# A change to a kernel

A Trainium2 kernel in raw Bass. Each change is traced through the code before it is run; then its result is given, and at the end why.

## The inputs

From the reference program:

~~~python
kernel_name = 'mk_cond_seq_d2_seqx_r8_5b48ae'
~~~

The reference program's inputs, by name, type and shape:

~~~text
x: float32 [32, 128, 128]
cond_1024: float32 [32, 128]
mask_BxSxSx11_ik0: int32 [32, 128, 128, 11]
L0_cond_W_mod: float32 [128, 768]
L0_cond_b_mod: float32 [768]
L0_cond_W_qkv: float32 [128, 3072]
L0_cond_W_out: float32 [1024, 128]
L0_cond_b_out: float32 [128]
L0_cond_W1: float32 [128, 512]
L0_cond_b1: float32 [512]
L0_cond_W2: float32 [512, 128]
L0_cond_b2: float32 [128]
L1_cond_W_self: float32 [128, 256]
L1_cond_b_self: float32 [128]
L1_cond_w_bias: float32 [11]
L1_cond_b_bias: float32 []
L1_cond_Wq: float32 [2, 128, 128]
L1_cond_bq: float32 [2, 128]
L1_cond_Wk: float32 [2, 128, 128]
L1_cond_bk: float32 [2, 128]
L1_cond_Wout: float32 [2, 16, 8, 128]
L1_cond_bout: float32 [2, 128]
~~~

## The kernel

This version passes the check below. Parts that the changes do not touch are left out, as marked.

~~~python
import numpy as np
import concourse.bass as bass
from concourse import mybir
from contextlib import ExitStack
B, T, D = 32, 128, 128
PAIRS = B // 2
HEADS, DH = 16, 64
INNER = HEADS * DH
CHUNKS = INNER // 128
MLP = 512
MCH = MLP // 128
EPS = 1e-5
QSCALE = DH ** -0.5
# ... lines 14 to 20 left out
ROWCH = B * NG // 128
# ... lines 22 to 32 left out
        self.parts = parts
class Step:
    def __init__(self, half, par):
        self.half, self.par, self.n = half, par, half * 2 + par
def zero_wait(eng, s, value):
    if not isinstance(value, int) or value > 0:
        eng.wait_ge(s, value)
KEPT = 12
def setup_phase(nc, g, a, ctx):
    def sb(name, shape, dt=F32):
        return ctx.enter_context(nc.sbuf_tensor(name, shape, dt))
    def sem(name):
        return ctx.enter_context(nc.semaphore(name))
    cT = sb("cT_sb", [128, B])
    sigT = sb("sigT", [128, B])
    siluT = sb("siluT", [128, B])
    w_mod = sb("w_mod_sb", [128, 6, 128])
    b_modT = sb("b_modT_sb", [128, 6])
    b2T = sb("b2T_sb", [128, 1])
    b_outT = sb("b_outT_sb", [128, 1])
# ... lines 53 to 65 stand in the diff
    small_loaded = sem("small_loaded")
    b_modT_loaded = sem("b_modT_loaded")
    rows_stored = sem("rows_stored")
    sig_exp = sem("sig_exp")
    silu_steps = sem("silu_steps")
    cols_ready = sem("cols_ready")
    rows_ready = sem("rows_ready")
    cols_saved = sem("cols_saved")
    hi_ready = sem("hi_ready")
# ... lines 75 to 92 stand in the diff
                (g.gqk_w[:], a["gqkT"]), (g.gqk_b[:], a["gbT"]), (g.gout_w[:], a["w_goutT"]),
                (g.b_self[:], a["b_self"].partition_broadcast(128)),
                (g.b_selfT[:], a["b_self"].rearrange("(p o) -> p o", o=1)),
                (g.b_gout[:], a["b_gout"].partition_broadcast(128)),
                (g.w_bias[:], a["w_bias"].partition_broadcast(128)),
                (g.b_bias[:], a["b_bias"].partition_broadcast(128)),
                (g.blockmask[:], a["blockmask"])]
        assert len(kept) == KEPT
        for dst, src in kept:
            sp.dma_start(dst, src).then_inc(g.kept_loaded, 16)
    def gpsimd(pool):
        pool.memset(g.ident[:], 0.0).then_inc(ident_steps, 1)
        pool.wait_ge(ident_steps, 1)
        pool.affine_select(out=g.ident[:], in_=g.ident[:], compare_op=ALU.not_equal, fill=1.0, base=0,
                           pattern=[[-1, 128]], channel_multiplier=1).then_inc(ident_steps, 1)
        small = [(b2T[:], a["b2T"]), (b_outT[:], a["b_out"].rearrange("(p o) -> p o", o=1))]
        for dst, src in small:
            pool.dma_start(dst, src).then_inc(small_loaded, 16)
    def store_rows(pool):
        pool.wait_ge(g.row_steps, 1)
        pool.dma_start(g.rows_d, rows[:]).then_inc(rows_stored, 16)
    def wait_rows(sp):
        sp.wait_ge(rows_stored, 16)
# ... lines 116 to 126 stand in the diff
        dve.wait_ge(sig_exp, 1)
        dve.tensor_scalar(sigT[:], sigT[:], 1.0, None, ALU.add).then_inc(silu_steps, 1)
        dve.wait_ge(silu_steps, 1)
        dve.reciprocal(siluT[:], sigT[:]).then_inc(silu_steps, 1)
# ... lines 131 to 140 stand in the diff
        dve.wait_ge(cols_saved, 1)
    def save_rows(dve):
        dve.wait_ge(small_loaded, 16 * 2)
        dve.wait_ge(cols_saved, 2)
        dve.tensor_scalar(g.modT[:, :, 5], g.modT[:, :, 4], b2T[:], None, ALU.mult)
        dve.tensor_scalar(g.modT[:, :, 7], g.modT[:, :, 6], b_outT[:], None, ALU.mult).then_inc(g.gate_cols_made, 1)
        dve.wait_ge(rows_ready, 1)
        dve.tensor_copy(rows[:], row_ps).then_inc(g.row_steps, 1)
    def split(dve, k):
        n = ORDER[k]
        cols = slice(n * SPLIT, (n + 1) * SPLIT)
        dve.wait_ge(hi_ready, k + 1)
        dve.scalar_tensor_tensor(out=g.wq_lo[:, cols], in0=w_raw[:, cols],
                                 scalar=QSCALE if n < 2 else 1.0,
                                 in1=g.wq_hi[:, cols].bitcast(F32),
                                 op0=ALU.mult, op1=ALU.subtract).then_inc(g.part_split[k], 1)
    def split_keys(pool):
        cols = slice(ORDER[1] * SPLIT, (ORDER[1] + 1) * SPLIT)
        pool.wait_ge(hi_ready, 2)
        pool.tensor_tensor(g.wq_lo[:, cols], w_raw[:, cols], g.wq_hi[:, cols].bitcast(F32),
                           ALU.subtract).then_inc(g.part_split[1], 1)
    def split_w1(dve):
        dve.wait_ge(hi_ready, PARTS + 1)
        dve.tensor_tensor(g.w1_lo[:], w1_raw[:], g.w1_hi[:].bitcast(F32), ALU.subtract).then_inc(g.w1_split, 1)
    def multiply_identity(pe, count):
        for n in range(count):
            pe.matmul(g.bank[2][:, 0:128], g.ident[:], g.ident[:], start=True, stop=True)
    def tensor(pe):
# ... lines 169 to 191 stand in the diff
    TS = T // PAIRS
    CELLS = BM + ROWCH * TS
    raw = g.early[:, 0:CELLS * L].bitcast(I32).rearrange("p (r l) -> p r l", l=L)
    val = g.early[:, CELLS * L:2 * CELLS * L].rearrange("p (r l) -> p r l", l=L)
    off = g.early[:, 0:PAIRS * BM]
    cells_loaded = sem("e_cells_loaded")
    cells_cast = sem("e_cells_cast")
    cells_summed = sem("e_cells_summed")
    cells_weighted = sem("e_cells_weighted")
    labels_summed = sem("e_labels_summed")
    sums_turned = sem("e_sums_turned")
    off_made = sem("e_off_made")
    adj_p = g.adj.rearrange("(i b) t m l -> i b t m l", b=2)
    MAIN = 16
    REST = NG - MAIN
    LOADS = 1 + ROWCH
    def sums_of(i, which):
        at = bass.ds(i * TS, TS) if not isinstance(i, int) else slice(i * TS, i * TS + TS)
        return g.sums[:, which].rearrange("p (j t) -> p j t", j=CELLS // TS)[:, :, at]
    def load(sp, i):
        toks = bass.ds(i * TS, TS) if not isinstance(i, int) else slice(i * TS, i * TS + TS)
# ... lines 213 to 218 left out
    def cast(act, i):
        act.wait_ge(cells_loaded, i * (16 * LOADS) + 16 * LOADS)
        zero_wait(act, labels_summed, i)
        act.activation(val, raw, ACT.Copy).then_inc(cells_cast, 1)
# ... lines 223 to 234 left out
    def turn_sums(pe, which):
        pe.wait_ge(labels_summed, PAIRS)
        for c in range(ROWCH):
            last = pe.transpose(g.bank[which][:, c * T:c * T + T],
                                g.sums[:, which, PAIRS * BM + c * T:PAIRS * BM + c * T + T], g.ident[:])
        last.then_inc(sums_turned, 1)
    def make_bias(dve):
        first = slice(0, PAIRS * BM)
# ... lines 243 to 249 left out
    def make_turned_bias(dve):
        first = slice(0, PAIRS * BM)
        by_row = lambda t, m: t.rearrange("p (r m) -> p r m", m=m)
        from_rows = lambda bank: [(by_row(bank[:, 0:4 * T], MAIN), slice(0, MAIN)),
                                  (by_row(bank[:, 4 * T:5 * T], REST), slice(MAIN, NG))]
        dve.wait_ge(g.edges_made, 1)
        dve.wait_ge(sums_turned, 1)
        for src, at in from_rows(g.bank[0]):
# ... lines 258 to 261 left out
        for src, at in from_rows(g.bank[1]):
# ... lines 263 to 266 left out
    return Programs(load=load, wait_raw_free=wait_raw_free, cast=cast, sum_cells=sum_cells, weigh=weigh, sum_labels=sum_labels,
                    turn_sums=turn_sums, make_bias=make_bias,
                    make_turned_bias=make_turned_bias)
def attention_phase(nc, g, ctx, setup, ffn, graph, edges):
    def sb(name, shape, dt=F32):
        return ctx.enter_context(nc.sbuf_tensor(name, shape, dt))
    def sem(name):
        return ctx.enter_context(nc.semaphore(name))
# ... lines 275 to 286 left out
    qk = g.wide[:].rearrange("p (c w b t) -> p c w b t", c=CHUNKS, w=2, b=2)
# ... lines 288 to 296 left out
    s_ps = [g.bank[n][:].rearrange("p (e j k) -> p e j k", e=2, j=4) for n in range(2)]
    t_ps = [g.bank[2][:, 512 * n:512 * n + 512] for n in range(2)]
    proj_ps = [g.bank[3][:, 512 * n:512 * n + 512] for n in range(2)]
# ... lines 300 to 327 left out
    V1, XT, OUT, QK0, QK1, V0 = ((14, 1), 2, 3, (4, 5, 6, 7), (8, 9, 11, 12), (10, 13))
# ... lines 329 to 335 left out
    def task_count(i, k):
        if not isinstance(i, int):
# ... lines 338 to 344 left out
    def more(i, k):
        return not isinstance(i, int) or 0 <= i + k < PAIRS
    LAST = PAIRS - 1
    def run_bodies(eng, body, last_body):
        body(0)
        body(1)
        with eng.Fori(2, PAIRS - 2) as i:
            body(i)
        body(PAIRS - 2)
        last_body()
    def load_x(eng, i):
        eng.dma_start(x_in[:], g.x_p[i]).then_inc(x_loaded, 16)
    def load_residual(eng, i):
        eng.dma_start(x_res[:], g.x_p[i]).then_inc(residual_loaded, 16)
    def sync(sp):
        def body(i):
            if more(i, 2):
                sp.wait_ge(xhat_ready, i * 2 + 4)
                load_x(sp, i + 2)
            if more(i, -1):
                wait_saved(sp, i, OUT)
                sp.dma_start(g.x1_p[i - 1], x1[:]).then_inc(x1_stored, 16)
                load_residual(sp, i)
# ... lines 368 to 375 stand in the diff
        setup.parts["wait_rows"](sp)
        load_residual(sp, 0)
        for k in range(6):
            sp.wait_ge(g.part_split[k], 1)
        edges.parts["load"](sp, 0)
        def last_body():
            ffn.parts["load_first"](sp)
            body(LAST)
        run_bodies(sp, body, last_body)
    def gpsimd(pool):
        def rstd_of(i):
            pool.wait_ge(ln_stats_made, i * 4 + 4)
            pool.tensor_tensor(rstd[:], meanvar[:, :, 1], ln_const[:, 0], ALU.add).then_inc(ln_var_eps, 1)
            pool.wait_ge(ln_var_eps, i + 1)
            pool.tensor_tensor(rstd[:], rstd[:], ln_const[:, 1], ALU.pow).then_inc(ln_rstd_made, 1)
        def normalise(i, unit):
            par = unit % 2
            pool.wait_ge(rsum_ready, i * 4 + (unit + 1))
            for grp in range(2):
                heads = slice(4 * grp, 4 * grp + 4)
# ... lines 396 to 398 left out
        def body(i):
            normalise(i, 1)
            normalise(i, 2)
            if isinstance(i, int) and i == 0:
# ... lines 403 to 409 left out
        setup.gpsimd(pool)
# ... lines 411 to 414 left out
        setup.parts["split_keys"](pool)
        graph.parts["mask_values"](pool)
        rstd_of(1)
        setup.parts["store_rows"](pool)
# ... lines 419 to 427 left out
    def tensor(pe):
# ... lines 429 to 434 left out
        def project_qk(i, k, parts=(None, None)):
            c = (QK0 + QK1).index(k)
            wait_bank(pe, i, k)
            for which in range(2):
                dst = proj_ps[k % 2][:, which * 256:which * 256 + 256]
                cols = slice(which * INNER + c * 128, which * INNER + c * 128 + 128)
                if parts[which] is not None:
                    setup.parts["wait_high"](pe, parts[which] + 1)
                pe.matmul(dst, g.wq_hi[:, cols], xT_hi[:], start=True, stop=False)
                pe.matmul(dst, g.wq_hi[:, cols], xT_lo[:], start=False, stop=False)
                if parts[which] is not None:
                    pe.wait_ge(g.part_split[parts[which]], 1)
                last = pe.matmul(dst, g.wq_lo[:, cols], xT_hi[:], start=False, stop=True)
            last.then_inc(proj_full[k % 2], 1)
        def project_v(i, k, half, b):
            wait_bank(pe, i, k)
            cols = slice(2 * INNER + half * 512, 2 * INNER + half * 512 + 512)
            toks = slice(b * T, b * T + T)
            dst = proj_ps[k % 2]
            pe.matmul(dst, xT_hi[:, toks], g.wq_hi[:, cols], start=True, stop=False)
            pe.matmul(dst, xT_hi[:, toks], g.wq_lo[:, cols], start=False, stop=False)
            pe.matmul(dst, xT_lo[:, toks], g.wq_hi[:, cols], start=False,
                      stop=True).then_inc(proj_full[k % 2], 1)
        def scores(i, unit, qk_body, qk_tasks):
# ... lines 459 to 462 left out
            for j in range(4):
                for e in range(2):
                    rows = slice(64 * e, 64 * e + 64)
                    c = 4 * half + j
                    last = pe.matmul(s_ps[par][:, e, j, :], qk[rows, c, 0, b, :], qk[rows, c, 1, b, :],
# ... lines 468 to 473 left out
            for m in range(4):
                last = pe.transpose(t_ps[grp][:, m * T:m * T + T], p[:, par, 4 * grp + m, :], g.ident[:])
            last.then_inc(turn_full[grp], 1)
        def probs_v(i, unit):
            half, b = unit // 2, unit % 2
            if half:
                wait_saved(pe, i - 1 + b, V1[b])
            else:
                wait_saved(pe, i - 1, V0[b])
            pe.wait_ge(turn_saved[0], i * 8 + (2 * unit + 2))
            pe.wait_ge(turn_saved[1], i * 4 + (unit + 2))
            for j in range(4):
                for e in range(2):
                    head = 8 * half + 2 * j + e
                    last = pe.matmul(t_ps[0][64 * e:64 * e + 64, j * T:j * T + T],
                                     v[:, b, head * DH:head * DH + DH], pT[:, 2 * j + e, :],
                                     start=True, stop=True)
            last.then_inc(turn_full[0], 1)
        def project_out(i):
# ... lines 493 to 499 stand in the diff
            dst = proj_ps[1][:, 0:2 * T]
            for c in range(CHUNKS):
                if c % 4 == 0 and isinstance(i, int) and i == PAIRS:
                    pe.wait_ge(turn_saved[0], LAST * 8 + 1 + WEIGHTED[1 if c == 0 else 3])
                hi, lo = (t[:, c].rearrange("p b t -> p (b t)") for t in (oT_hi, oT_lo))
                pe.matmul(dst, g.w_out_hi[:, c, :], hi, start=(c == 0), stop=False)
                pe.matmul(dst, g.w_out_hi[:, c, :], lo, start=False, stop=False)
                last = pe.matmul(dst, g.w_out_lo[:, c, :], hi, start=False, stop=(c == CHUNKS - 1))
            last.then_inc(proj_full[1], 1)
        def turn_back(i):
            pe.wait_ge(gated, i)
            for b in range(2):
                last = pe.transpose(proj_ps[1][:, (2 + b) * T:(3 + b) * T], gatedT[:, b, :], g.ident[:])
            last.then_inc(turned_back, 1)
        def body(i):
            nxt = more(i, 1)
            scores(i, 2, i - 1, QK1)
            project_v(i, V1[1], 1, 1)
            turn_p(i, 0, 0)
# ... lines 519 to 526 left out
            scores(i, 3, i - 1, QK1)
            if nxt:
                pe.wait_ge(xT_split, i * 2 + 4)
                project_qk(i, QK0[0])
            turn_p(i, 1, 0)
            turn_p(i, 1, 1)
            if nxt:
                for k in QK0[1:]:
                    project_qk(i, k)
            probs_v(i, 1)
            if nxt:
                project_qk(i, QK1[0])
                scores(i, 4, i, QK0)
            turn_p(i, 2, 0)
            turn_p(i, 2, 1)
            if nxt:
                project_qk(i, QK1[1])
                project_v(i, V0[0], 0, 0)
            probs_v(i, 2)
            if nxt:
                scores(i, 5, i, QK0)
                project_qk(i, QK1[2])
            turn_p(i, 3, 0)
            turn_p(i, 3, 1)
            if nxt:
                project_qk(i, QK1[3])
                project_v(i, V0[1], 0, 1)
# ... lines 554 to 569 left out
        def last_probs_v(unit):
            half, b = unit // 2, unit % 2
            if half:
                wait_saved(pe, LAST - 1 + b, V1[b])
            else:
                wait_saved(pe, LAST - 1, V0[b])
            pe.wait_ge(turn_saved[0], LAST * 8 + 1 + TURNED[unit])
            pe.wait_ge(turn_saved[1], LAST * 4 + (unit + 2))
            for j in range(4):
                for e in range(2):
                    head = 8 * half + 2 * j + e
                    last = pe.matmul(last_ps[unit % 2][64 * e:64 * e + 64, j * T:j * T + T],
                                     v[:, b, head * DH:head * DH + DH], last_pT[unit % 2][:, 2 * j + e, :],
                                     start=True, stop=True)
            last.then_inc(turn_full[0], 1)
        def last_body():
            scores(LAST, 2, LAST - 1, QK1)
            project_v(LAST, V1[1], 1, 1)
            turn_last(0, 0)
            turn_last(0, 1)
            scores(LAST, 3, LAST - 1, QK1)
# ... lines 591 to 596 stand in the diff
            turn_back(LAST)
            last_probs_v(1)
            turn_last(2, 0)
            turn_last(2, 1)
            turn_last(3, 0)
            turn_last(3, 1)
            last_probs_v(2)
            last_probs_v(3)
        setup.tensor(pe)
        turn_x(-1)
        setup.parts["stay_awake"](pe)
        pe.wait_ge(xT_split, 2)
# ... lines 609 to 628 stand in the diff
    def scalar(act):
        def save(i, k, dst):
            act.wait_ge(proj_full[k % 2], task_count(i, k))
            act.activation(dst, proj_ps[k % 2], ACT.Copy).then_inc(proj_saved[k % 2], 1)
        def save_qk(i, k):
            c = (QK0 + QK1).index(k)
            save(i, k, qk[:, c].rearrange("p w b t -> p (w b t)"))
        def save_v(i, k, half, b):
            save(i, k, v[:, b, half * 512:half * 512 + 512])
        def save_turned(i, unit):
            act.wait_ge(turn_full[1], i * 4 + (unit + 1))
            act.activation(pT[:, 4:8, :].rearrange("p m t -> p (m t)"), t_ps[1], ACT.Copy).then_inc(turn_saved[1], 1)
        def exps(i, unit, first, count):
            par = unit % 2
            if first == 0:
                act.wait_ge(max_ready, i * 4 + (unit + 1))
            for m in range(first, first + count):
                j, e = m // 2, m % 2
                act.activation(p[:, par, m, :], s_ps[par][:, e, j, :], ACT.Exp,
                               bias=neg_max[:, par, 4 * e + j:4 * e + j + 1],
                               accum_out=p_sum[:, par, m:m + 1]).then_inc(exp_done, 1)
        def body(i):
            nxt = more(i, 1)
            save_v(i, V1[1], 1, 1)
            save_turned(i, 0)
            exps(i, 2, 0, 8)
# ... lines 655 to 660 stand in the diff
            save_turned(i, 1)
            if nxt:
                save_qk(i, QK0[1])
            exps(i, 3, 0, 2)
            if nxt:
                save_qk(i, QK0[2])
            exps(i, 3, 2, 2)
            if nxt:
                save_qk(i, QK0[3])
            exps(i, 3, 4, 4)
            if nxt:
                save_qk(i, QK1[0])
            save_turned(i, 2)
            if nxt:
                save_qk(i, QK1[1])
                exps(i, 4, 0, 4)
                save_v(i, V0[0], 0, 0)
                exps(i, 4, 4, 4)
                save_qk(i, QK1[2])
            save_turned(i, 3)
            if nxt:
                save_qk(i, QK1[3])
                exps(i, 5, 0, 4)
                save_v(i, V0[1], 0, 1)
                exps(i, 5, 4, 4)
                save_v(i, V1[0], 1, 0)
        def last_body():
            save_v(LAST, V1[1], 1, 1)
            act.wait_ge(turn_full[1], LAST * 4 + 1)
            exps(LAST, 2, 0, 8)
            act.wait_ge(turn_full[1], LAST * 4 + 2)
            exps(LAST, 3, 0, 8)
            edges.parts["cast"](act, LAST)
            ffn.parts["load_gelu"](act)
            save_turned(LAST, 2)
            act.wait_ge(turn_full[1], LAST * 4 + 4)
            act.activation(last_pT[1][:, 4:8, :].rearrange("p m t -> p (m t)"), t_ps[1],
                           ACT.Copy).then_inc(turn_saved[1], 1)
            for unit in (2, 3):
                half, b = unit // 2, unit % 2
                act.wait_ge(turn_full[0], LAST * 8 + WEIGHTED[unit])
                act.activation(oT_hi[:, 4 * half:4 * half + 4, b, :],
                               last_ps[unit % 2].rearrange("p (c t) -> p c t", c=4),
# ... lines 704 to 710 stand in the diff
        exps(0, 1, 0, 8)
        save_v(-1, V1[0], 1, 0)
        run_bodies(act, body, last_body)
    def vector(dve):
        def ln_moments(i):
            dve.wait_ge(x_loaded, i * 16 + 16)
            for b in range(2):
                dve.bn_stats(stats[:, b, :], x_in[:, b, :]).then_inc(ln_stats_made, 1)
        def ln_aggregate():
            for b in range(2):
                dve.bn_aggr(meanvar[:, b, :], stats[:, b, :]).then_inc(ln_stats_made, 1)
        def ln_apply(i):
            dve.wait_ge(ln_rstd_made, i + 1)
            for b in range(2):
                dve.tensor_scalar(xhat[:, b, :], x_in[:, b, :], meanvar[:, b, 0:1], rstd[:, b:b + 1],
                                  ALU.subtract, ALU.mult).then_inc(xhat_ready, 1)
        def modulate(i):
            dve.tensor_copy(shsc[:], g.modT[:, bass.ds(i * 2 + 2, 2), 0:2]
                            if not isinstance(i, int) else g.modT[:, 2 * i + 2:2 * i + 4, 0:2]
                            ).then_inc(shsc_ready, 1)
# ... lines 731 to 741 left out
        def row_max(i, unit):
            par = unit % 2
            dve.wait_ge(scores_ready, i * 4 + (unit + 1))
            dve.tensor_reduce(out=neg_max[:, par, :].rearrange("p (e j) -> p e j", e=2), in_=s_ps[par],
                              op=ALU.max, axis=AX.X, negate=True).then_inc(max_ready, 1)
# ... lines 747 to 762 left out
        def split_w_out():
            dve.wait_ge(w_out_high, 1)
            dve.tensor_tensor(g.w_out_lo[:], g.w_out_raw, g.w_out_hi[:].bitcast(F32),
                              ALU.subtract).then_inc(w_out_split, 1)
        def gate(i):
            dve.tensor_copy(gate_cols[:], g.modT[:, bass.ds(i * 2 - 2, 2), 6:8]
                            if not isinstance(i, int) else g.modT[:, 2 * i - 2:2 * i, 6:8]
# ... lines 770 to 772 left out
            for b in range(2):
                last = dve.tensor_scalar(gatedT[:, b, :], proj_ps[1][:, b * T:b * T + T], gate_cols[:, b, 0:1],
                                         gate_cols[:, b, 1:2], ALU.mult, ALU.add)
            last.then_inc(gated, 1)
        def residual(i):
            dve.wait_ge(residual_loaded, i * 16)
            if not isinstance(i, int) or i > 1:
                dve.wait_ge(x1_stored, (i - 1) * 16)
            dve.wait_ge(turned_back, i)
            flat = lambda t: t[:].rearrange("p b f -> p (b f)")
            dve.tensor_tensor(flat(x1), proj_ps[1][:, 2 * T:4 * T], flat(x_res), ALU.add).then_inc(proj_saved[1], 1)
        def body(i):
            nxt, second_next = more(i, 1), more(i, 2)
            row_max(i, 2)
            invert_sums(i, 1)
            save_turned(i, 0)
            if nxt:
                modulate(i)
            if more(i, -1):
                gate(i)
# ... lines 793 to 801 stand in the diff
            edges.parts["sum_cells"](dve, i)
            save_oT(i, 1)
            if second_next:
                ln_moments(i + 2)
            invert_sums(i, 3)
            if nxt:
                row_max(i, 4)
            if second_next:
                dve.wait_ge(ln_stats_made, i * 4 + 10)
            save_turned(i, 2)
            if second_next:
                ln_aggregate()
            edges.parts["sum_labels"](dve, i)
            save_oT(i, 2)
            if nxt:
                row_max(i, 5)
                invert_sums(i, 4)
            save_turned(i, 3)
# ... lines 820 to 825 stand in the diff
            dve.tensor_copy(last_pT[unit % 2][:, 4 * grp:4 * grp + 4, :].rearrange("p m t -> p (m t)"),
                            t_ps[1] if grp else last_ps[unit % 2]).then_inc(turn_saved[grp], 1)
        def save_last_oT(unit):
            half, b = unit // 2, unit % 2
            src = last_ps[unit % 2].rearrange("p (c t) -> p c t", c=4)
            hi = oT_hi[:, 4 * half:4 * half + 4, b, :]
            if unit < 2:
                dve.wait_ge(turn_full[0], LAST * 8 + WEIGHTED[unit])
                dve.tensor_copy(hi, src).then_inc(oT_high, 1)
            dve.wait_ge(oT_high, LAST * 4 + (unit + 1))
            dve.tensor_tensor(oT_lo[:, 4 * half:4 * half + 4, b, :], src, hi.bitcast(F32),
                              ALU.subtract).then_inc(turn_saved[0], 1)
        def last_body():
            invert_sums(LAST, 1)
            ffn.parts["moments_first"](dve)
            row_max(LAST, 2)
            save_last(0, 0)
            save_last(0, 1)
            row_max(LAST, 3)
            save_last(1, 0)
            save_last(1, 1)
            invert_sums(LAST, 2)
            ffn.parts["normalise_first"](dve)
            invert_sums(LAST, 3)
            gate(LAST)
            save_last_oT(0)
            residual(LAST)
            save_last_oT(1)
            save_last(2, 0)
            save_last(3, 0)
            edges.parts["sum_cells"](dve, LAST)
            save_last_oT(2)
            save_last_oT(3)
            ffn.parts["split_first"](dve)
            gate(PAIRS)
            residual(PAIRS)
        for n in range(2):
            dve.memset(neg_max[:], 0.0).then_inc(turn_saved[n], 1)
            dve.wait_ge(turn_saved[n], 1)
        def save_first(k, dst):
# ... lines 866 to 897 stand in the diff
        sp.dma_start(g.x1_p[PAIRS - 1], x1[:]).then_inc(x1_stored, 16)
    return Programs(sync=sync, gpsimd=gpsimd, tensor=tensor, scalar=scalar, vector=vector,
                    store_last_x1=store_last_x1)
def step_from(s, k):
    return Step(s.half + (s.par + k) // 2, (s.par + k) % 2)
def more(s, k):
    return not isinstance(s.n, int) or 0 <= s.n + k < PAIRS
def at(s, n):
    return isinstance(s.n, int) and s.n == n
def ffn_phase(nc, g, ctx, graph, edges):
    def sb(name, shape, dt=F32):
        return ctx.enter_context(nc.sbuf_tensor(name, shape, dt))
    def sem(name):
        return ctx.enter_context(nc.semaphore(name))
    def sems(name):
        return [sem(f"{name}{n}") for n in range(2)]
    x_in = sb("f_x_in", [128, 2, 2, D])
    x_res = sb("f_x_res", [128, 2, 2, D])
    x2 = sb("f_x2", [128, 2, 2, D])
# ... lines 917 to 930 left out
    hid_ps = [g.bank[n][:].rearrange("p (c t) -> p c t", c=MCH) for n in range(2)]
    first_turn_ps, next_turn_ps = g.bank[0][:, 0:2 * T], g.bank[2][:, 0:2 * T]
    back_ps = g.bank[2][:, 512:512 + 2 * D]
    out_ps = [g.bank[3][:, 512 * n:512 * n + 2 * T] for n in range(2)]
# ... lines 935 to 965 left out
    def sync(sp, store_last_x1=None, first=False):
        def load_x(s):
            sp.dma_start(x_in[:, s.par], g.x1_p[s.n]).then_inc(x_loaded[s.par], 16)
        def body(s):
            if more(s, 4):
# ... lines 971 to 973 left out
                load_x(step_from(s, 4))
        if first:
            sp.wait_ge(g.x1_stored, 2 * 16)
            load_x(Step(0, 0))
            load_x(Step(0, 1))
# ... lines 979 to 982 left out
        run_bodies(sp, body, start=-1)
    def gpsimd(pool, part=None):
# ... lines 985 to 1003 left out
        if part == "second":
            rstd_of(Step(0, 1))
            return
        if part == "first":
# ... lines 1008 to 1016 left out
        begin = graph.parts["pool_steps"](pool)
# ... lines 1018 to 1024 left out
    def tensor(pe, first=False):
# ... lines 1026 to 1031 left out
        def hidden(s, first):
            if first == 0:
                pe.wait_ge(xT_split, s.n * 2 + 2)
            for c in range(first, first + 2):
                dst, cols = hid_ps[s.par][:, c, :], slice(c * 128, c * 128 + 128)
                pe.matmul(dst, g.w1_hi[:, cols], xT_hi[:], start=True, stop=False)
                pe.matmul(dst, g.w1_hi[:, cols], xT_lo[:], start=False, stop=False)
                last = pe.matmul(dst, g.w1_lo[:, cols], xT_hi[:], start=False, stop=True)
# ... lines 1040 to 1068 left out
        begin = graph.parts["tensor_steps"](pe)
# ... lines 1070 to 1101 left out
    def scalar(act, first=False):
# ... lines 1103 to 1107 left out
        def modulate(s):
# ... lines 1109 to 1111 left out
            for b in range(2):
                last = act.activation(xT[:, b, :], turn_ps(s)[:, b * T:b * T + T], ACT.Identity,
                                      scale=mod_cols[:, s.par, b, 3:4], bias=mod_cols[:, s.par, b, 2:3])
            last.then_inc(modulated, 1)
        def gate(s):
# ... lines 1117 to 1119 left out
            for b in range(2):
                last = act.activation(gatedT[:, b, :], out_ps[s.par][:, b * T:b * T + T], ACT.Identity,
                                      scale=gate_cols[:, s.par, b, 4:5], bias=gate_cols[:, s.par, b, 5:6])
# ... lines 1123 to 1137 left out
        begin = graph.parts["scalar_steps"](act)
# ... lines 1139 to 1156 left out
    def vector(dve, part=None):
# ... lines 1158 to 1170 left out
        def copy_cols(dst, s, ready):
            at = bass.ds(s.n * 2, 2) if not isinstance(s.n, int) else slice(2 * s.n, 2 * s.n + 2)
            dve.tensor_copy(dst[:, s.par], g.modT[:, at, :]).then_inc(ready, 1)
        def split(s):
# ... lines 1175 to 1186 left out
        def sum_rows(s):
            at = bass.ds(s.n * 2, 2) if not isinstance(s.n, int) else slice(2 * s.n, 2 * s.n + 2)
            dve.wait_ge(x2_ready, s.n + 1)
            dve.reduce_sum(g.nonzero[:, at], x2[:, s.par], AX.X).then_inc(g.rows_summed, 1)
        def test_rows(s):
            at = bass.ds(s.n * 2, 2) if not isinstance(s.n, int) else slice(2 * s.n, 2 * s.n + 2)
            dve.wait_ge(g.rows_summed, s.n + 1)
            dve.tensor_scalar(g.nonzero[:, at], g.nonzero[:, at], 0.0, None, ALU.not_equal).then_inc(g.rows_tested, 1)
        def body(s):
# ... lines 1196 to 1203 left out
            if more(s, 1):
                split(step_from(s, 1))
# ... lines 1206 to 1215 left out
        if part == "moments":
            moments(Step(0, 0))
            return
        if part == "normalise":
# ... lines 1220 to 1223 left out
        if part == "split":
            split(Step(0, 0))
# ... lines 1226 to 1229 left out
        begin = graph.parts["vector_steps"](dve)
# ... lines 1231 to 1240 left out
        begin.row_max(pair(0), 0)
# ... lines 1242 to 1248 left out
    return Programs(sync=sync, gpsimd=gpsimd, tensor=tensor, scalar=scalar, vector=vector,
# ... lines 1250 to 1252 left out
                    split_first=lambda dve: vector(dve, "split"), moments_first=lambda dve: vector(dve, "moments"),
                    normalise_first=lambda dve: vector(dve, "normalise"),
                    load_gelu=lambda act: load_table(act, ACT.Gelu, tables_loaded))
def graph_phase(nc, g, ctx, edges):
    def sb(name, shape, dt=F32):
        return ctx.enter_context(nc.sbuf_tensor(name, shape, dt))
    def sem(name):
        return ctx.enter_context(nc.semaphore(name))
    def sems(name):
        return [sem(f"{name}{n}") for n in range(2)]
    HC = 128 // NG
    KC = HC * NG
    GCH = -(-GH // HC)
    HM = GH * NG
# ... lines 1267 to 1290 left out
    aff_ps = [g.bank[n][:].rearrange("p (s c) -> p s c", s=2)[:, :, 0:HM]
              .rearrange("p s (d h m) -> p s d h m", d=2, h=GH // 2) for n in range(2)]
    wT_ps = [g.bank[3][:, 0:GCH * T], g.bank[2][:, 512:512 + GCH * T]]
    first_k_ps, next_k_ps = g.bank[2][:, 768:768 + 2 * BM], g.bank[3][:, GCH * T:GCH * T + 2 * BM]
    turns_ps = g.bank[2][:, 0:512]
    vo_ps = g.bank[3][:, 512:1024]
# ... lines 1297 to 1337 left out
    def bias_at(s, b):
        at = s.n * BM + b * NG
        return slice(at, at + NG) if isinstance(s.n, int) else bass.ds(at, NG)
    def mask_values(pool):
# ... lines 1342 to 1344 left out
        for c in range(GCH):
            heads = min(HC, GH - c * HC)
            part = v_mask[:, c * HC:c * HC + heads, :]
            for base, mult, step_h in ((0, 1, -NG), (NG - 1, -1, NG)):
                pool.affine_select(out=part, in_=part, compare_op=ALU.is_ge, fill=0.0, base=base,
# ... lines 1350 to 1353 left out
    def set_constants(dve):
# ... lines 1355 to 1438 left out
    def tensor(pe, steps=False):
# ... lines 1440 to 1447 left out
        def self_features(s):
            pe.wait_ge(xT_saved, s.n + 1)
            zero_wait(pe, q_saved, s.n)
            for b in range(2):
                last = pe.matmul(turns_ps[:, b * D:b * D + D], xT[:, b * T:b * T + T], g.w_self[:, 0, :],
# ... lines 1453 to 1478 left out
        def affinity(s, b):
# ... lines 1480 to 1483 left out
            for d in range(2):
                for half in range(2):
                    rows = slice(64 * half, 64 * half + 64)
# ... lines 1487 to 1501 left out
        def weights_v(s, b):
            pe.wait_ge(v_saved, unit_count(s, b))
            for d in range(2):
                pe.wait_ge(wT_saved[d], unit_count(s, b))
                for c in range(GCH):
                    rows = min(KC, HM - c * KC)
                    heads = slice(c * HC, c * HC + rows // NG)
# ... lines 1509 to 1540 left out
        if steps:
# ... lines 1542 to 1544 left out
            begin.wait_keys = lambda count: pe.wait_ge(k_saved, count)
            return begin
        run_bodies(pe, body)
    def scalar(act, steps=False):
        def save_xT(s):
            act.wait_ge(xT_full, s.n + 1)
            act.activation(xT[:], turns_ps[:, 0:2 * T], ACT.Copy).then_inc(xT_saved, 1)
# ... lines 1552 to 1556 left out
        def copy_keys(s):
            act.wait_ge(selfT_saved, s.n + 1)
            zero_wait(act, v_full, unit_count(step_from(s, -2), 1))
            act.activation(kvT6[:, s.par], selfT[:, :, 0:NG].unsqueeze(2).broadcast_to([128, 2, HC, NG]),
                           ACT.Copy).then_inc(kv6_ready, 1)
        def save_q(s):
            act.wait_ge(q_full, s.n + 1)
            for d in range(2):
                last = act.activation(qT[:, d].rearrange("p b t -> p (b t)"), turns_ps[:, d * 2 * T:d * 2 * T + 2 * T],
                                      ACT.Identity, bias=q_bias[:, d:d + 1], scale=GSCALE)
# ... lines 1567 to 1581 left out
        def save_wT(s, b):
            for d in range(2):
                act.wait_ge(wT_full[d], unit_count(s, b))
                full_rows = HM // KC
                act.activation(wT[:, d, 0:full_rows, :].rearrange("p c t -> p (c t)"),
                               wT_ps[d][0:KC, 0:full_rows * T], ACT.Copy)
                rest = HM - full_rows * KC
                act.activation(wT[0:rest, d, full_rows, :], wT_ps[d][0:rest, full_rows * T:GCH * T],
                               ACT.Copy).then_inc(wT_saved[d], 1)
# ... lines 1591 to 1616 left out
    def vector(dve, steps=False):
        def nonzero_row(s, b):
            at = s.n * 2 + b
            return g.nonzero[:, at:at + 1] if isinstance(at, int) else g.nonzero[:, bass.ds(at, 1)]
# ... lines 1621 to 1643 left out
        def row_max(s, b):
            dve.wait_ge(biased, unit_count(s, b))
            dve.reduce_max(by_head(w_max[:, b]), by_half(aff_ps[b]), AX.X).then_inc(max_ready, 1)
# ... lines 1647 to 1660 left out
        def body(s):
            here, nxt, second = more(s, 0), more(s, 1), more(s, 2)
            if here:
                add_bias(s, 1)
                row_max(s, 1)
# ... lines 1666 to 1676 left out
            if nxt:
                add_bias(step_from(s, 1), 0)
                row_max(step_from(s, 1), 0)
# ... lines 1680 to 1683 left out
        if steps:
            begin = Kept()
            begin.save_self, begin.add_bias, begin.row_max = save_self, add_bias, row_max
# ... lines 1687 to 1689 left out
    return Programs(sync=sync, gpsimd=gpsimd, tensor=tensor, scalar=scalar, vector=vector, mask_values=mask_values,
                    set_constants=set_constants,
                    pool_steps=lambda pool: gpsimd(pool, True), tensor_steps=lambda pe: tensor(pe, True),
                    scalar_steps=lambda act: scalar(act, True), vector_steps=lambda dve: vector(dve, True))
def build(nc, a):
    with ExitStack() as ctx:
        def sb(name, shape, dt=F32):
            return ctx.enter_context(nc.sbuf_tensor(name, shape, dt))
        g = Kept()
        g.rows_d = nc.dram_tensor("rows_scratch", (B, D), F32, kind="Internal").ap()
        x1_d = nc.dram_tensor("x1_scratch", (B, T, D), F32, kind="Internal").ap()
        x2_d = nc.dram_tensor("x2_scratch", (B, T, D), F32, kind="Internal").ap()
# ... lines 1702 to 1707 left out
        g.modT = sb("modT", [128, B, COLS])
        g.wq_hi = sb("w_qkv_hi", [128, 3 * INNER], F32R)
# ... lines 1710 to 1721 left out
        g.w_self = sb("w_self_sb", [128, 2, D])
        g.b_selfT = sb("b_selfT_sb", [128, 1])
        g.nonzero = sb("nonzero_rows", [128, B])
# ... lines 1725 to 1735 left out
        g.row_steps = ctx.enter_context(nc.semaphore("row_steps"))
        g.part_split = [ctx.enter_context(nc.semaphore(f"part_split{k}")) for k in range(3 * INNER // 512)]
        g.w1_split = ctx.enter_context(nc.semaphore("w1_split"))
# ... lines 1739 to 1744 left out
        g.bank = [ctx.enter_context(nc.psum_tensor(f"banks{n}", [128, 1024], F32)) for n in range(4)]
        setup = setup_phase(nc, g, a, ctx)
        edges = edge_phase(nc, g, ctx)
        graph = graph_phase(nc, g, ctx, edges)
        ffn = ffn_phase(nc, g, ctx, graph, edges)
        attention = attention_phase(nc, g, ctx, setup, ffn, graph, edges)
        with nc.Block() as block:
            @block.sync
            def _(sp):
                attention.sync(sp)
                ffn.sync(sp, attention.parts["store_last_x1"])
                graph.sync(sp)
            @block.gpsimd
            def _(pool):
                attention.gpsimd(pool)
                ffn.gpsimd(pool)
                graph.gpsimd(pool)
            @block.tensor
            def _(pe):
                attention.tensor(pe)
                ffn.tensor(pe)
                graph.tensor(pe)
            @block.scalar
            def _(act):
                attention.scalar(act)
                ffn.scalar(act)
                graph.scalar(act)
            @block.vector
            def _(dve):
                attention.vector(dve)
                ffn.vector(dve)
                graph.vector(dve)
def kernel(**inputs):
# ... lines 1778 to 1785 left out
    laid = {
        "x": t["x"], "cT": t["cond_1024"].T, "mask": t["mask_BxSxSx11_ik0"],
        "w_mod": t["L0_cond_W_mod"], "b_mod": t["L0_cond_b_mod"],
        "b_modT": t["L0_cond_b_mod"].reshape(6, D).T,
# ... lines 1790 to 1792 left out
        "w_selfT": t["L1_cond_W_self"].T, "b_self": t["L1_cond_b_self"],
# ... lines 1794 to 1805 left out
    a["out"] = nc.dram_tensor("out_0", (B, T, D), F32, kind="ExternalOutput").ap()
# ... lines 1807 to 1809 left out
~~~

## The check

Each version is built for the chip and then run in the instruction-level simulator with its race detector on. The run must end, and the outputs must be finite and agree with the reference within bounds. A version can fail by a data race, a semaphore race, a deadlock, NaN or inf, wrong values, a read of memory that it has not written, or a refusal by the build. The simulator fills memory that was never written with NaN and refuses most reads of bytes that still belong to an earlier tile.

## Change 1, to the kernel above

~~~diff
--- before.py
+++ after.py
@@ -53,13 +53,14 @@
     w_raw = g.early[:, 0:3 * INNER]
     w1_raw = sb("w1_raw", [128, MLP])
     rows = sb("rows_sb", [B, 128])
-    col_ps = g.bank[0][:, 0:6 * B].rearrange("p (j b) -> p j b", j=6)
-    row_ps = g.bank[1][0:B, 0:128]
+    first_col_ps = g.bank[0][:, 0:2 * B].rearrange("p (j b) -> p j b", j=2)
+    rest_col_ps = g.bank[2][:, 512:512 + 4 * B].rearrange("p (j b) -> p j b", j=4)
+    row_ps = g.bank[2][0:B, 640:768]
     SPLIT = 512
     PARTS = 3 * INNER // SPLIT
     ORDER = (0, 2, 1, 3, 4, 5)
     cond_loaded = sem("cond_loaded")
-    wmod_loaded = sem("wmod_loaded")
+    wmod_loaded = [sem(f"wmod_loaded{n}") for n in range(2)]
     wself_loaded = sem("wself_loaded")
     wqkv_loaded = [sem(f"wqkv_loaded{n}") for n in range(PARTS)]
     w1_loaded = sem("w1_loaded")
@@ -75,18 +76,22 @@
     ident_steps = sem("ident_steps")
     COL_OF = (0, 1, 3, 4, 5, 2)
     COL_AT = (0, 1, 2, 3, 4, 6)
-    WARM, AWAKE = 10, 6
+    FIRST = 2
+    WARM, AWAKE = 6, 6
+    def col_ps(n):
+        return first_col_ps[:, n, :] if n < FIRST else rest_col_ps[:, n - FIRST, :]
     def load_condition(sp):
         sp.dma_start(cT[:], a["cT"]).then_inc(cond_loaded, 16)
     def sync(sp):
-        sp.dma_start(w_mod[:], a["w_mod"].rearrange("p (j f) -> p j f", j=6)).then_inc(wmod_loaded, 16)
+        w_mod_d = a["w_mod"].rearrange("p (j f) -> p j f", j=6)
+        sp.dma_start(w_mod[:, 0:FIRST], w_mod_d[:, 0:FIRST]).then_inc(wmod_loaded[0], 16)
         sp.dma_start(b_modT[:], a["b_modT"]).then_inc(b_modT_loaded, 16)
         for n in ORDER:
             sp.dma_start(w_raw[:, n * SPLIT:(n + 1) * SPLIT],
                          a["w_qkv"][:, n * SPLIT:(n + 1) * SPLIT]).then_inc(wqkv_loaded[n], 16)
-            if n == ORDER[2]:
-                sp.dma_start(g.w_self[:],
-                             a["w_selfT"].rearrange("(j p) f -> p j f", j=2)).then_inc(wself_loaded, 16)
+        sp.dma_start(w_mod[:, FIRST:], w_mod_d[:, FIRST:]).then_inc(wmod_loaded[1], 16)
+        sp.dma_start(g.w_self[:],
+                     a["w_selfT"].rearrange("(j p) f -> p j f", j=2)).then_inc(wself_loaded, 16)
         sp.dma_start(w1_raw[:], a["w1"]).then_inc(w1_loaded, 16)
         kept = [(g.w_out_raw, a["w_out"].rearrange("(c p) f -> p c f", c=CHUNKS)),
                 (g.b1T[:], a["b1T"]), (g.w2[:], a["w2"].rearrange("(c p) f -> p c f", c=MCH)),
@@ -116,11 +121,15 @@
     def scalar(act):
         act.wait_ge(cond_loaded, 16)
         act.activation(sigT[:], cT[:], ACT.Exp, scale=-1.0).then_inc(sig_exp, 1)
-        for n in ORDER:
-            act.wait_ge(wqkv_loaded[n], 16)
-            cols = slice(n * SPLIT, (n + 1) * SPLIT)
-            act.activation(g.wq_hi[:, cols], w_raw[:, cols], ACT.Copy,
-                           scale=QSCALE if n < 2 else 1.0).then_inc(hi_ready, 1)
+        for k in range(4):
+            cast(act, k)
+    def cast(act, k):
+        n = ORDER[k]
+        act.wait_ge(wqkv_loaded[n], 16)
+        cols = slice(n * SPLIT, (n + 1) * SPLIT)
+        act.activation(g.wq_hi[:, cols], w_raw[:, cols], ACT.Copy,
+                       scale=QSCALE if n < 2 else 1.0).then_inc(hi_ready, 1)
+    def cast_w1(act):
         act.wait_ge(w1_loaded, 16)
         act.activation(g.w1_hi[:], w1_raw[:], ACT.Copy).then_inc(hi_ready, 1)
     def make_silu(dve):
@@ -131,10 +140,10 @@
         dve.wait_ge(silu_steps, 2)
         dve.tensor_tensor(siluT[:], siluT[:], cT[:], ALU.mult).then_inc(silu_steps, 1)
     def save_columns(dve, part):
-        dve.wait_ge(cols_ready, 1)
+        dve.wait_ge(cols_ready, 1 if part.start == 0 else 2)
         dve.wait_ge(b_modT_loaded, 16)
         for n, j in list(enumerate(COL_OF))[part]:
-            last = dve.tensor_scalar(g.modT[:, :, COL_AT[n]], col_ps[:, n, :], b_modT[:, j:j + 1],
+            last = dve.tensor_scalar(g.modT[:, :, COL_AT[n]], col_ps(n), b_modT[:, j:j + 1],
                                      float(n in (1, 3)), ALU.add, ALU.add)
         last.then_inc(cols_saved, 1)
     def wait_first_columns(dve):
@@ -169,23 +178,26 @@
         pe.wait_ge(ident_steps, 2)
         multiply_identity(pe, WARM)
         pe.wait_ge(silu_steps, 3)
-        pe.wait_ge(wmod_loaded, 16)
-        for n, j in enumerate(COL_OF):
-            last = pe.matmul(col_ps[:, n, :], w_mod[:, j, :], siluT[:], start=True, stop=True)
+        make_columns(pe, 0)
+    def make_columns(pe, rest):
+        pe.wait_ge(wmod_loaded[rest], 16)
+        for n, j in list(enumerate(COL_OF))[FIRST:] if rest else list(enumerate(COL_OF))[:FIRST]:
+            last = pe.matmul(col_ps(n), w_mod[:, j, :], siluT[:], start=True, stop=True)
         last.then_inc(cols_ready, 1)
     def make_rows(pe):
         pe.wait_ge(wself_loaded, 16)
         pe.matmul(row_ps, cT[:], g.w_self[:, 1, :], start=True, stop=True).then_inc(rows_ready, 1)
     def wait_high(pe, steps):
         pe.wait_ge(hi_ready, steps)
-    def wait_columns(pe):
-        pe.wait_ge(cols_saved, 2)
+    def wait_columns(pe, count):
+        pe.wait_ge(cols_saved, count)
     return Programs(sync=sync, gpsimd=gpsimd, tensor=tensor, scalar=scalar, store_rows=store_rows, wait_rows=wait_rows,
                     make_silu=make_silu, save_columns=save_columns, save_rows=save_rows, split=split,
                     split_w1=split_w1, make_rows=make_rows, split_keys=split_keys,
                     wait_columns=wait_columns, wait_high=wait_high,
                     stay_awake=lambda pe: multiply_identity(pe, AWAKE), wait_first_columns=wait_first_columns,
-                    load_condition=load_condition)
+                    load_condition=load_condition, cast=cast, cast_w1=cast_w1,
+                    make_columns=lambda pe: make_columns(pe, 1))
 def edge_phase(nc, g, ctx):
     def sem(name):
         return ctx.enter_context(nc.semaphore(name))
@@ -368,8 +380,8 @@
             if more(i, 1):
                 edges.parts["wait_raw_free"](sp, i + 1)
                 edges.parts["load"](sp, i + 1)
+        load_x(sp, 0)
         setup.parts["load_condition"](sp)
-        load_x(sp, 0)
         setup.sync(sp)
         sp.wait_ge(xhat_ready, 2)
         load_x(sp, 1)
@@ -493,7 +505,6 @@
             wait_bank(pe, i, OUT)
             if isinstance(i, int) and i == 1:
                 pe.wait_ge(g.kept_loaded, KEPT * 16)
-                pe.wait_ge(g.w1_split, 1)
                 pe.wait_ge(w_out_split, 1)
             if not (isinstance(i, int) and i == PAIRS):
                 pe.wait_ge(turn_saved[0], i * 8 + 1)
@@ -591,6 +602,7 @@
             turn_last(1, 0)
             turn_last(1, 1)
             project_out(LAST)
+            pe.wait_ge(g.w1_split, 1)
             pe.wait_ge(exp_done, LAST * 32 + 24)
             ffn.parts["turn_first"](pe)
             last_probs_v(0)
@@ -609,20 +621,22 @@
         project_qk(-1, QK0[0], parts=(0, 1))
         for k in QK0[1:]:
             project_qk(-1, k)
-        setup.parts["make_rows"](pe)
         project_qk(-1, QK1[0], parts=(2, 3))
-        setup.parts["wait_columns"](pe)
+        setup.parts["wait_columns"](pe, 1)
         scores(0, 0, -1, QK0)
         project_qk(-1, QK1[1])
+        setup.parts["make_columns"](pe)
+        setup.parts["make_rows"](pe)
         pe.wait_ge(g.part_split[4], 1)
         project_v(-1, V0[0], 0, 0)
-        pe.wait_ge(g.row_steps, 1)
         scores(0, 1, -1, QK0)
         project_qk(-1, QK1[2])
         project_qk(-1, QK1[3])
         project_v(-1, V0[1], 0, 1)
         pe.wait_ge(g.part_split[5], 1)
         project_v(-1, V1[0], 1, 0)
+        setup.parts["wait_columns"](pe, 2)
+        pe.wait_ge(g.row_steps, 1)
         run_bodies(pe, body, last_body)
         project_out(PAIRS)
         turn_back(PAIRS)
@@ -655,6 +669,7 @@
             if isinstance(i, int) and i == 0:
                 act.wait_ge(g.kept_loaded, KEPT * 16)
                 act.activation(g.w_out_hi[:], g.w_out_raw, ACT.Copy).then_inc(w_out_high, 1)
+                setup.parts["cast_w1"](act)
             edges.parts["cast"](act, i)
             if nxt:
                 save_qk(i, QK0[0])
@@ -704,7 +719,11 @@
                                ACT.Copy).then_inc(oT_high, 1)
             ffn.parts["modulate_first"](act)
         setup.scalar(act)
-        for k in QK0 + QK1[:2]:
+        save_qk(-1, QK0[1])
+        setup.parts["cast"](act, 4)
+        save_qk(-1, QK0[3])
+        setup.parts["cast"](act, 5)
+        for k in QK1[:2]:
             save_qk(-1, k)
         exps(0, 0, 0, 8)
         save_qk(-1, QK1[3])
@@ -793,9 +812,6 @@
             save_oT(i, 0)
             if more(i, -1):
                 residual(i)
-            else:
-                split_w_out()
-                graph.parts["set_constants"](dve)
             invert_sums(i, 2)
             row_max(i, 3)
             save_turned(i, 1)
@@ -820,6 +836,11 @@
             if second_next:
                 ln_apply(i + 2)
             save_oT(i, 3)
+            if isinstance(i, int) and i == 0:
+                split_w_out()
+            if isinstance(i, int) and i == 1:
+                graph.parts["set_constants"](dve)
+                setup.parts["split_w1"](dve)
         def save_last(unit, grp):
             count = LAST * 4 + (unit + 1) if grp else LAST * 8 + TURNED[unit]
             dve.wait_ge(turn_full[grp], count)
@@ -866,32 +887,34 @@
             dve.wait_ge(proj_full[k % 2], task_count(-1, k))
             dve.tensor_copy(dst, proj_ps[k % 2]).then_inc(proj_saved[k % 2], 1)
         part = setup.parts
-        part["make_silu"](dve)
+        save_first_qk = lambda k: save_first(k, qk[:, (QK0 + QK1).index(k)].rearrange("p w b t -> p (w b t)"))
         ln_moments(0)
         dve.wait_ge(ln_stats_made, 2)
         ln_aggregate()
+        part["make_silu"](dve)
         ln_apply(0)
         part["save_columns"](dve, slice(0, 2))
         part["wait_first_columns"](dve)
         modulate(-1)
         part["split"](dve, 0)
+        part["split"](dve, 2)
+        save_first_qk(QK0[0])
+        part["split"](dve, 3)
+        save_first_qk(QK0[2])
+        part["split"](dve, 4)
+        row_max(0, 0)
+        part["split"](dve, 5)
         part["save_columns"](dve, slice(2, 6))
-        for k in range(2, 4):
-            part["split"](dve, k)
         part["save_rows"](dve)
-        part["split"](dve, 4)
+        save_first(V0[0], v[:, 0, 0:512])
         ln_moments(1)
-        row_max(0, 0)
         dve.wait_ge(ln_stats_made, 6)
         ln_aggregate()
-        save_first(V0[0], v[:, 0, 0:512])
-        part["split"](dve, 5)
+        save_first_qk(QK1[2])
         row_max(0, 1)
-        save_first(QK1[2], qk[:, (QK0 + QK1).index(QK1[2])].rearrange("p w b t -> p (w b t)"))
         invert_sums(0, 0)
         ln_apply(1)
         save_first(V0[1], v[:, 1, 0:512])
-        part["split_w1"](dve)
         run_bodies(dve, body, last_body)
     def store_last_x1(sp):
         wait_saved(sp, PAIRS, OUT)
~~~

### Trace

1. The hunks, in order.
- Setup buffers: `col_ps` splits into `first_col_ps` (bank[0] 0:64) and `rest_col_ps` (bank[2] 512:640). `row_ps` moves from bank[1] to bank[2][0:32, 640:768]. `wmod_loaded` becomes two semaphores.
- Setup loads: `w_mod` arrives in two DMAs, the second after all the `w_qkv` parts, with `w_self` behind it. WARM drops from 10 to 6.
- Scalar casts: four run in `setup.scalar`; casts 4 and 5 and `cast_w1` go elsewhere.
- `save_columns`: `cols_ready` 1 for the first part, 2 for the rest.
- PE setup: `make_columns(pe, 0/1)` and `wait_columns(pe, count)`.
- Sync: `load_x(sp, 0)` goes ahead of `load_condition`.
- `w1_split` wait: moves from `project_out(1)` to `last_body`.
- PE prologue: columns and rows come after `project_qk(-1, QK1[1])`.
- ACT `body(0)` gains `cast_w1`. The ACT prologue saves tasks 5 and 7 with casts 4 and 5 between.
- DVE: `split_w_out`, `set_constants` and `split_w1` go to the ends of bodies 0 and 1. The prologue is reordered and DVE takes saves 4 and 6.

2. Does each `w_mod` half arrive before its use? `make_columns(pe, 0)` waits `wmod_loaded[0]` for 16, and COL_OF entries 0 and 1 give j = 0, 1, which is `w_mod[:, 0:2]`. The rest waits `wmod_loaded[1]` for 16 and reads j = 3, 4, 5, 2, inside `w_mod[:, 2:]`. Each DMA has its own semaphore, so no partial count can satisfy the other. `siluT` is covered by `silu_steps` 3. Closed.

3. Does `hi_ready` still mean the same part? ACT issues casts 0..3 (values 1..4), save 5, cast 4 (5), save 7, cast 5 (6), then `cast_w1` in `body(0)` (7). `split(k)` waits k+1, `split_w1` waits PARTS+1 = 7, `split_keys` waits 2. ACT alone increments it. `w1_raw` has its own buffer, so the late cast reads intact data. Closed.

4. Do the prologue saves deadlock? Tasks are QK0 = 4,5,6,7, QK1 = 8,9,11,12, V0 = 10,13, V1[0] = 14. DVE saves 4, 6, 10, 11, 13. ACT saves 5, 7, 8, 9, 12, 14. Every task has exactly one saver.
- Task 4 needs splits 0 and 1: DVE does split 0 before waiting for task 4, and Pool does split 1.
- DVE split 2 needs `hi_ready` 3 and split 3 needs 4, both from casts that precede any ACT save.
- Task 6 needs the bank of 4, saved by DVE. Split 4 needs cast 4, after save 5; task 5 needs no further DVE work.
- PE task 8 needs splits 2 and 3 and save 6, all ahead of DVE `row_max(0, 0)`. PE then waits `cols_saved` 1, done earlier, and runs `scores(0, 0)`, which releases `row_max`.
- Split 5 needs cast 5, after save 7; ACT reaches it without `row_max`.
- DVE then waits `cols_ready` 2. PE reaches `make_columns` after task 9, whose bank needs save 7. Closed.
- Save 10 follows `save_rows`; PE waits only `part_split[4]` and save 8. ACT `exps(0, 0)` needs `row_max(0, 0)`, already done. Save 11 on DVE precedes `row_max(0, 1)`; PE `scores(0, 1)` does not need that maximum. No cycle is visible.

5. Can two engines' increments of `proj_saved` be confused? Even: 2, 4, 6 on DVE, 8 on ACT, 10 on DVE, 12 and 14 on ACT. Task k+2 is projected only after `wait_bank` sees k saved, and its saver waits `proj_full`. For odd tasks 5, 7, 9 are ACT and 11, 13 are DVE, chained the same way. The body of `wait_bank` is left out; nothing printed changes it.

6. Is bank[0] free for `scores(0, 0)`? `first_col_ps` is read by `save_columns(slice(0, 2))`, which raises `cols_saved` to 1, and PE waits for 1. `scores(0, 1)` writes bank[1], which no setup output uses now. Both close.

7. Is bank[2] 512:1024 (one 2 KiB bank, also `t_ps[1]`) free? `multiply_identity` writes 0:128, in the other 2 KiB bank. The first `turn_p` is inside `run_bodies`, after `wait_columns(pe, 2)` and `g.row_steps` 1, so columns and rows have both been read. Closed against later users.

8. Are the columns and the row safe against each other inside that bank? `rest_col_ps` is bank[2] 512:640 and `row_ps` is 640:768: different bytes, same 2 KiB bank. PE issues:
`last.then_inc(cols_ready, 1)`
`pe.wait_ge(wself_loaded, 16)`
`pe.matmul(row_ps, cT[:], g.w_self[:, 1, :], ...)`.
DVE issues `dve.wait_ge(cols_ready, 1 if part.start == 0 else 2)` and four `tensor_scalar` reads of `col_ps(n)` on all 128 partitions. `rows_ready` is waited for only later, in `save_rows`. PE waits for `cols_saved` 2 only just before `run_bodies`.
Does another wait order the two? DVE's earlier waits (`hi_ready` 6, `scores_ready` 1) are satisfied by work that does not follow `make_rows`. The only new gate on PE is `wself_loaded`, a DMA completion that DVE does not control. So once `cols_ready` reaches 2, DVE may read while PE writes partitions 0..31 of the same bank. The Trainium skill's PSUM page says a TensorE write and a VectorE read on one bank and quadrant at once raise PSUM_COLLISION, disjoint columns included. Quadrant 0 is shared.
Before the change, columns were in bank[0] and the row in bank[1], so the missing wait did no harm.

9. Is the overlap reachable? The last `w_qkv` part, the `w_mod` rest and `w_self` follow each other on the SP queue. DVE may stand at `cols_ready` 2 after split 5, while PE stands at `wself_loaded`; the row matmul then starts during the four reads. An early `w_self` gives the same pair. Nothing forces either order.

10. Do the row matmul's start flags damage the columns? It clears bits, not data, and each column matmul is a complete group. Values survive; only the concurrent access is at fault.

11. The moved splits. `split_w_out` ends `body(0)` on DVE and waits `w_out_high`, which ACT raises in its `body(0)`. PE waits `w_out_split` in `project_out(1)`, and DVE needs that output only in `gate(1)`. `split_w1` ends `body(1)`, and PE waits for it in `last_body` before `turn_first`. The backing of `g.w_out_raw` and the writes of `set_constants` are left out.

12. Edge load over `w_raw`: sync still waits all six `part_split` before `edges.parts["load"](sp, 0)`. `modT` columns 4 and 6 are read after `cols_saved` 2. `load_x(sp, 1)` still waits `xhat_ready` 2. Closed.

13. Weighing: no deadlock, miscount or unwritten read appears. The one open place is step 8, a PE write and DVE reads of one PSUM bank and quadrant that nothing orders. It is possible rather than certain in time, but a detector that looks for ordering by bank would report it in the prologue, before any output. The doubt is whether disjoint columns are reported. The forecast is a bank conflict between `make_rows` and `save_columns(slice(2, 6))`.

Verdict before the run: it fails with a data race (chance of passing: 36 in 100).

### Result

The version failed with a data race.

~~~text
PsumBankConflict: PSUM bank conflict (core 0): DVE READ(banks2) and the earlier PE WRITE(banks2) both use PSUM bank 5, partitions 0-31, and nothing orders them: the earlier instruction is PE instruction #65 and engine DVE is only synchronized with PE instructions through #64.
Prior Instruction I-971 :  PE Matmult wait:S[wself_loaded]>=16 out=[dt.float32@banks2_set+640:[[1024, 32], [1, 128]]] in=[dt.float32@w_self_sb_set+128:[[256, 128], [1, 128]], dt.float32@cT_sb_set:[[32, 128], [1, 32]]] start_tensor_calc=True stop_tensor_calc=True tile_size=(128, 32) tile_position=(0, 0)  update:S[rows_ready]++1
Current Instruction I-4474 : DVE TensorScalarPtr wait:S[b_modT_loaded]>=16 out=[dt.float32@modT_set+2:[[256, 128], [8, 32]]] in=[dt.float32@banks2_set+512:[[1024, 128], [1, 32]], dt.float32@b_modT_sb_set+3:[[6, 128], [1, 1]], 0] op0=AluOpType.add reverse0=False op1=AluOpType.add reverse1=False apply_transpose=False is_tensor_scalar_addr=False is_scalar_tensor_tensor=False is_tensor_tensor_scan=False negate_second_output=False 
~~~

## Trying a fix

Step 8 found it: PE #65, the `row_ps` matmul at `banks2+640`, follows the column matmul (#64) that raises `cols_ready` to 2, so DVE's read at `+512` of bank 5 is unordered with it. A repair must put the row's write before that count; swapping the two calls does.

~~~diff
--- before.py
+++ after.py
@@ -626,6 +626,6 @@
         scores(0, 0, -1, QK0)
         project_qk(-1, QK1[1])
+        setup.parts["make_rows"](pe)
         setup.parts["make_columns"](pe)
-        setup.parts["make_rows"](pe)
         pe.wait_ge(g.part_split[4], 1)
         project_v(-1, V0[0], 0, 0)
~~~

The row matmul now precedes the column matmuls on PE, so `cols_ready` 2 covers it too, and no PE write enters bank 5 until `cols_saved` 2 and `row_steps` 1. No count changes. Both loads come from SP without a compute wait, so no cycle arises. Row data survives the columns' start flags, which clear bits only. The risk left is a second fault that the first hid, in the moved splits, `set_constants` or left-out waits. Chance of passing: 77 in 100.

The patched version passed the check.

The pass, in the simulator and not on a chip, confirms that `cols_ready` 2 now also covers the row matmul. That cures the fault with no new wait or count, and both split loads stay. Given up is the chance to start the four column matmuls before `wself_loaded` reaches 16. The phrase "no PE write enters bank 5" holds only after the column matmuls, which now follow the row there. The try's claim that a repair must put the row's write before that count is too strict: DVE could also wait for `rows_ready` before it reads the columns, PE could wait for `cols_saved` 2 before the row matmul, or the row could stand in another bank that is free. The pass does not test the moved hunks one by one.

## Why change 1 failed

The deciding rule comes from the message and from the Trainium skill's PSUM page: two engines on one bank and 32-partition quadrant must be ordered, disjoint columns included. Before the change the columns stood in `g.bank[0]` and the row in `g.bank[1]`, and that separation was the protection. By that page a chip would be harmed where the accesses overlap in time: PSUM_COLLISION, with wrong data mostly read.

The trace in hindsight. Step 8 decided it, and the message repeats its pair. The result settles the doubt in step 13: disjoint columns are reported. The hedge in steps 9 and 13 concerned timing; the checker's report speaks only of missing order. Step 5 rested on the left-out body of `wait_bank`, step 4 on the left-out part of `scores`, step 7 on the left-out `turn_x`, and step 11 named its own left-out lines. The trace named no second fault, and the patched version, which only swaps the two calls on PE, showed none in its run.

To carry over. When a change moves outputs that had separate PSUM banks into one bank, list every access there by TensorE, VectorE and ScalarE, reads and writes alike, and check every pair of two different engines in the same quadrant: one access of the pair must be ordered after the other. A reader's wait must cover every earlier PE write there, not just the one that made its own columns, and a PE write that comes later must wait for the read.
